# A change to a kernel

A Trainium2 kernel in raw Bass. Each change is traced through the code before it is run; then its result is given, and at the end why.

## The inputs

From the reference program:

~~~python
kernel_name = 'mk_adaln_ffn_d1_seqx_r4_e3015e'
_drawn_inputs = setup_inputs
def setup_inputs(seed: int=0):
    np.random.seed(seed)
    _w = jnp.asarray
    def _rec_inputs():
        import jax
        import jax.numpy as jnp
        _rk = jax.random.key(seed)
        x = -7.109e-05 + 0.9999 * jax.random.normal(jax.random.fold_in(_rk, 1), (64, 64, 1024), jnp.float32)
        _lenS = 64 - jax.random.randint(jax.random.fold_in(_rk, 7), (64,), 0, max(1, 64 // 4) + 1, jnp.int32)
        _lenS2 = 64 - jax.random.randint(jax.random.fold_in(_rk, 8), (64,), 0, max(1, 64 // 4) + 1, jnp.int32)
        itok_B_0_15 = jax.random.randint(jax.random.fold_in(_rk, 11), (64,), 0, 16, jnp.int32)
        return (x, itok_B_0_15)
    x, itok_B_0_15 = _rec_inputs()
    def _L0_cond_setup():
        import jax, jax.numpy as jnp
        import numpy as np
        NUM_CONDITIONS = 16
        IN_CH = 64
        OUT_CH = 64
        B = 64
        T = 1024
        key = jax.random.key(seed)
        k_x, k_w, k_c = jax.random.split(key, 3)
        x = jax.random.normal(k_x, (B, IN_CH, T), dtype=jnp.float32)
        bound = float(np.sqrt(6.0 / IN_CH))
        weights = jax.random.uniform(k_w, (NUM_CONDITIONS, IN_CH, OUT_CH), dtype=jnp.float32, minval=-bound, maxval=bound)
        condition = jax.random.randint(k_c, (B,), 0, NUM_CONDITIONS, dtype=jnp.int64)
        return {'x': x, 'weights': weights, 'condition': condition}
    _L0_cond_all = _L0_cond_setup()
    _L0_cond_in = {k: v for k, v in _L0_cond_all.items() if k in ('weights',)}
    del _L0_cond_all
    def _L0_ffn_setup():
        import jax, jax.numpy as jnp
        import numpy as np
        B, S, D_IN, D_OUT = (2, 512, 1024, 1024)
        E, K, R = (8, 2, 16)
        SCALING = 32.0 / 16.0
        key = jax.random.key(seed)
        ks = jax.random.split(key, 6)
        x = jax.random.normal(ks[0], (B, S, D_IN), dtype=jnp.float32)
        gate_w = jax.random.normal(ks[1], (E, D_IN), dtype=jnp.float32) * 0.02
        base_w = jax.random.normal(ks[2], (D_OUT, D_IN), dtype=jnp.float32) * 0.02
        base_b = jax.random.normal(ks[3], (D_OUT,), dtype=jnp.float32) * 0.02
        lora_A = jax.random.normal(ks[4], (E, R, D_IN), dtype=jnp.float32) * 0.02
        lora_B = jax.random.normal(ks[5], (E, D_OUT, R), dtype=jnp.float32) * 0.02
        return {'x': x, 'gate_w': gate_w, 'base_w': base_w, 'base_b': base_b, 'lora_A': lora_A, 'lora_B': lora_B}
    _L0_ffn_all = _L0_ffn_setup()
    _L0_ffn_in = {k: v for k, v in _L0_ffn_all.items() if k in ('gate_w', 'base_w', 'base_b', 'lora_A', 'lora_B')}
    del _L0_ffn_all
    return {'x': x, 'itok_B_0_15': itok_B_0_15, 'L0_cond_weights': _L0_cond_in['weights'], 'L0_ffn_gate_w': _L0_ffn_in['gate_w'], 'L0_ffn_base_w': _L0_ffn_in['base_w'], 'L0_ffn_base_b': _L0_ffn_in['base_b'], 'L0_ffn_lora_A': _L0_ffn_in['lora_A'], 'L0_ffn_lora_B': _L0_ffn_in['lora_B']}
def setup_inputs(seed=0):
    import zlib
    import numpy as np
    out = dict(_drawn_inputs(seed))
    spreads = {}
    factors = {'L0_ffn_base_b': 4.057}
    for name, (base, spread) in spreads.items():
        noise = np.random.default_rng([zlib.crc32(name.encode()), seed]).standard_normal(out[name].shape)
        drawn = base * np.exp(spread * noise) if base else spread * noise
        out[name] = jnp.asarray(drawn.astype(out[name].dtype))
    for name, factor in factors.items():
        out[name] = (out[name] * factor).astype(out[name].dtype)
    return out
~~~

## The kernel

This version passes the check below.

~~~python
from contextlib import ExitStack
import concourse.bass as bass
from concourse import mybir
ALU = mybir.AluOpType
ACT = mybir.ActivationFunctionType
F32 = mybir.dt.float32
F32R = mybir.dt.float32r
I32 = mybir.dt.int32
U32 = mybir.dt.uint32
AX_X = mybir.AxisListType.X
P = 128
TOP_K = 2
SCALING = 32.0 / 16.0
def adaln_ffn_kernel(
    nc: bass.Bass,
    x: bass.AP,
    condition: bass.AP,
    cond_w: bass.AP,
    proj_w: bass.AP,
    lora_b: bass.AP,
    base_b: bass.AP,
    out: bass.AP,
):
    B, CH, T = x.shape
    O = out.shape[2]
    ER = lora_b.shape[0]
    N = proj_w.shape[1]
    NE = N - O - ER
    RANK = ER // NE
    KT = T // P
    CONDITIONS = cond_w.shape[1] // CH
    PAIRS = B * CH // P
    HALF_K = KT // 2
    assert 2 * CH == P and ER == P and KT % 2 == 0 and PAIRS % 2 == 0 and O % 8 == 0
    BW = (N + 2) // 3 + (N + 2) // 3 % 2
    BANKS = [(0, BW), (BW, 2 * BW), (2 * BW, N)]
    TAIL = O - 2 * BW
    RANKS = (TAIL, TAIL + ER)
    GATES = (TAIL + ER, TAIL + ER + NE)
    STAGES = 4
    x_pairs = x.rearrange("(n two) c t -> n (two c) t", two=2)
    out_pairs = out.rearrange("(n two) c o -> n (two c) o", two=2)
    with ExitStack() as ctx:
        def sb(name, shape, dt):
            return ctx.enter_context(nc.sbuf_tensor(name, shape, dt))
        def sem(name):
            return ctx.enter_context(nc.semaphore(name))
        w_raw = sb("w_raw", [P, STAGES, N], F32)
        w_hi = sb("w_hi", [P, KT, N], F32R)
        w_lo = sb("w_lo", [P, KT, N], F32R)
        lb_raw = sb("lb_raw", [P, O], F32)
        lb_hi = sb("lb_hi", [P, O], F32R)
        lb_lo = sb("lb_lo", [P, O], F32R)
        bias = sb("bias", [P, O], F32)
        cw = sb("cw", [P, cond_w.shape[1]], F32)
        cond_sb = sb("cond_sb", [1, B], I32)
        ident = sb("ident", [P, P], F32)
        earlier = sb("earlier", [P, NE, NE], F32)
        x_sb = sb("x_sb", [P, 2, T], F32)
        w_pair = sb("w_pair", [P, 2, P], F32)
        y_hi = sb("y_hi", [P, 2, KT, P], F32R)
        y_lo = sb("y_lo", [P, 2, KT, P], F32R)
        res = sb("res", [P, 2, O], F32)
        logits_sb = sb("logits_sb", [P, NE], F32)
        top = sb("top", [P, 1], F32)
        below = sb("below", [P, NE], F32)
        exps = sb("exps", [P, NE], F32)
        greater = sb("greater", [P, NE, NE], F32)
        ties = sb("ties", [P, NE, NE], F32)
        rank = sb("rank", [P, NE], F32)
        chosen = sb("chosen", [P, NE], F32)
        sum_exps = sb("sum_exps", [P, 1], F32)
        scale = sb("scale", [P, 1], F32)
        gate = sb("gate", [P, NE], F32)
        low = sb("low", [P, ER], F32)
        lowT_hi = sb("lowT_hi", [P, P], F32R)
        lowT_lo = sb("lowT_lo", [P, P], F32R)
        acc = ctx.enter_context(nc.psum_tensor("acc", [P, 2, 3, 512], F32))
        mixed = ctx.enter_context(nc.psum_tensor("mixed", [P, 2, 512], F32))
        cond_in = sem("cond_in")
        cw_in = sem("cw_in")
        w_in = [sem(f"w_in{i}") for i in range(STAGES)]
        lb_in = sem("lb_in")
        bias_in = sem("bias_in")
        w_hi_ready = sem("w_hi_ready")
        w_ready = sem("w_ready")
        lb_hi_ready = sem("lb_hi_ready")
        lb_ready = sem("lb_ready")
        w_pair_zero = sem("w_pair_zero")
        ident_zero = sem("ident_zero")
        consts_ready = sem("consts_ready")
        x_in = [sem("x_in0"), sem("x_in1")]
        stored = [sem("stored0"), sem("stored1")]
        sel_ready = sem("sel_ready")
        mix_done = sem("mix_done")
        y_hi_ready = sem("y_hi_ready")
        y_ready = sem("y_ready")
        proj_done = sem("proj_done")
        logits_ready = sem("logits_ready")
        top_ready = sem("top_ready")
        below_ready = sem("below_ready")
        exp_ready = sem("exp_ready")
        compared = sem("compared")
        ties_ready = sem("ties_ready")
        ahead_ready = sem("ahead_ready")
        rank_ready = sem("rank_ready")
        chosen_ready = sem("chosen_ready")
        sum_exps_ready = sem("sum_exps_ready")
        scale_ready = sem("scale_ready")
        gate_ready = sem("gate_ready")
        low_ready = sem("low_ready")
        lowT_done = sem("lowT_done")
        lowT_hi_ready = sem("lowT_hi_ready")
        lowT_ready = sem("lowT_ready")
        lora_done = sem("lora_done")
        sum_ready = sem("sum_ready")
        res_ready = sem("res_ready")
        block = ctx.enter_context(nc.Block())
        LOOPS = (PAIRS - 4) // 2
        @block.sync
        def _(sp):
            sp.dma_start(cond_sb[:, :], condition).then_inc(cond_in, 16)
            for half in range(2):
                sp.dma_start(cw[half * CH:(half + 1) * CH, :], cond_w).then_inc(cw_in, 16)
            def load_x(j, c):
                sp.dma_start(x_sb[:, c % 2, :], x_pairs[2 * j + c]).then_inc(x_in[c % 2], 16)
            load_x(0, 0)
            for k in range(KT):
                if k >= STAGES:
                    sp.wait_ge(w_hi_ready, k - STAGES + 1)
                    sp.wait_ge(w_ready, k - STAGES + 1)
                sp.dma_start(w_raw[:, k % STAGES, :], proj_w[k * P:(k + 1) * P, :]).then_inc(w_in[k % STAGES], 16)
                if k == 0:
                    load_x(0, 1)
            sp.dma_start(bias[:, :], base_b.partition_broadcast(P)).then_inc(bias_in, 16)
            sp.dma_start(lb_raw[:, :], lora_b).then_inc(lb_in, 16)
            def step(j, c, first=False, last=False):
                s = 2 * j + c
                if not last:
                    mixed_halves = 2 * s + 2 if type(j) is int else sp.snap(2 * s + 2)
                    sp.wait_ge(sum_ready, s + 1)
                    sp.wait_ge(mix_done, mixed_halves)
                    load_x(j, c + 2)
                if not first:
                    store(j, c - 1)
            def store(j, c):
                sp.wait_ge(res_ready, 2 * j + c + 1)
                sp.dma_start(out_pairs[2 * j + c], res[:, c % 2, :]).then_inc(stored[c % 2], 16)
            step(0, 0, first=True)
            step(0, 1)
            with sp.Fori(0, LOOPS) as j:
                for u in (2, 3):
                    step(j, u)
            for s in (PAIRS - 2, PAIRS - 1):
                step(0, s, last=True)
            store(0, PAIRS - 1)
            for i in range(2):
                sp.wait_ge(stored[i], 16 * (PAIRS // 2))
        @block.gpsimd
        def _(pool):
            nc.gpsimd.memset(w_pair[:, :, :], 0.0).then_inc(w_pair_zero, 1)
            nc.gpsimd.memset(ident[:, :], 0.0).then_inc(ident_zero, 1)
            nc.gpsimd.memset(earlier[:, :, :], 0.0).then_inc(ident_zero, 1)
            pool.wait_ge(ident_zero, 2)
            for e in range(1, NE):
                nc.gpsimd.memset(earlier[:, e, 0:e], 1.0).then_inc(consts_ready, 1)
            nc.gpsimd.affine_select(out=ident[:, :], in_=ident[:, :], compare_op=ALU.not_equal, fill=1.0, base=0,
                                    pattern=[[-1, P]], channel_multiplier=1).then_inc(consts_ready, 1)
            def select(j, c):
                if c >= 2:
                    pool.wait_ge(mix_done, 2 * (2 * j + c) - 2)
                pool.wait_ge(sum_ready, 2 * j + c - 1) if c >= 2 else pool.wait_ge(consts_ready, NE)
                for b in range(2):
                    if b == 1 or c == 1:
                        pool.wait_ge(sel_ready, 2 * (2 * j + c) + b)
                    half = slice(b * CH, (b + 1) * CH)
                    cond = pool.value_load(cond_sb[0:1, bass.ds(4 * j + 2 * c + b, 1)], min_val=0,
                                           max_val=CONDITIONS - 1)
                    nc.gpsimd.tensor_copy(w_pair[half, c % 2, half], cw[half, bass.ds(cond * CH, CH)]) \
                        .then_inc(sel_ready, 1)
            def add_bias(j, c):
                if c >= 2:
                    pool.wait_ge(stored[c % 2], 16 * (j + c // 2))
                pool.wait_ge(x_in[c % 2], 16 * (j + c // 2 + 1))
                pool.wait_ge(sel_ready, 2 * min(PAIRS, 2 * j + c + 2) if type(j) is int else 2 * (2 * j + c + 2))
                nc.gpsimd.tensor_tensor(res[:, c % 2, :], x_sb[:, c % 2, :], bias[:, :], ALU.add).then_inc(sum_ready, 1)
            pool.wait_ge(cond_in, 16)
            pool.wait_ge(cw_in, 32)
            pool.wait_ge(w_pair_zero, 1)
            select(0, 0)
            select(0, 1)
            pool.wait_ge(bias_in, 16)
            add_bias(0, 0)
            select(0, 2)
            add_bias(0, 1)
            select(0, 3)
            with pool.Fori(0, LOOPS) as j:
                for u in (2, 3):
                    add_bias(j, u)
                    select(j, u + 2)
            add_bias(0, PAIRS - 2)
            add_bias(0, PAIRS - 1)
        @block.scalar
        def _(act):
            def y_high(j, c):
                if c >= 2:
                    act.wait_ge(proj_done, 2 * j + c - 1)
                for h in range(2):
                    act.wait_ge(mix_done, 2 * (2 * j + c) + h + 1)
                    nc.scalar.copy(y_hi[:, c % 2, h * HALF_K:(h + 1) * HALF_K, :],
                                   mixed[:, h, :].rearrange("p (k m) -> p k m", m=P)).then_inc(y_hi_ready, 1)
            def gate_exp(j, c):
                act.wait_ge(below_ready, 2 * j + c + 1)
                nc.scalar.activation(exps[:, :], below[:, :], ACT.Exp).then_inc(exp_ready, 1)
            def lowT_high(j, c):
                act.wait_ge(lowT_done, 2 * j + c + 1)
                if c >= 1:
                    act.wait_ge(lora_done, 2 * j + c)
                nc.scalar.copy(lowT_hi[:, :], mixed[:, 0, 0:P]).then_inc(lowT_hi_ready, 1)
            y_high(0, 0)
            for k in range(KT):
                act.wait_ge(w_in[k % STAGES], 16 * (k // STAGES + 1))
                nc.scalar.copy(w_hi[:, k, :], w_raw[:, k % STAGES, :]).then_inc(w_hi_ready, 1)
            act.wait_ge(lb_in, 16)
            nc.scalar.copy(lb_hi[:, :], lb_raw[:, :]).then_inc(lb_hi_ready, 1)
            def step(j, c, first=False, last=False):
                if not first:
                    gate_exp(j, c - 1)
                    lowT_high(j, c - 1)
                if not last:
                    y_high(j, c + 1)
            step(0, 0, first=True)
            step(0, 1)
            with act.Fori(0, LOOPS) as j:
                for u in (2, 3):
                    step(j, u)
            step(0, PAIRS - 2)
            step(0, PAIRS - 1, last=True)
            gate_exp(0, PAIRS - 1)
            lowT_high(0, PAIRS - 1)
        @block.vector
        def _(dve):
            def y_low(j, c):
                for h in range(2):
                    dve.wait_ge(y_hi_ready, 2 * (2 * j + c) + h + 1)
                    ks = slice(h * HALF_K, (h + 1) * HALF_K)
                    nc.vector.tensor_tensor(y_lo[:, c % 2, ks, :], mixed[:, h, :].rearrange("p (k m) -> p k m", m=P),
                                            y_hi[:, c % 2, ks, :].bitcast(F32), ALU.subtract).then_inc(y_ready, 1)
            def gating(j, c):
                n = 2 * j + c + 1
                logits = logits_sb[:, :]
                here = logits.unsqueeze(2).broadcast_to([P, NE, NE])
                other = logits.unsqueeze(1).broadcast_to([P, NE, NE])
                dve.wait_ge(proj_done, n)
                nc.vector.tensor_copy(logits_sb[:, :], acc[:, c % 2, 2, GATES[0]:GATES[1]]).then_inc(logits_ready, 1)
                dve.wait_ge(logits_ready, n)
                nc.vector.reduce_max(top[:, :], logits, AX_X).then_inc(top_ready, 1)
                nc.vector.tensor_tensor(ties[:, :, :], other, here, ALU.is_equal).then_inc(compared, 1)
                dve.wait_ge(top_ready, n)
                nc.vector.tensor_scalar(below[:, :], logits, top[:, :], None, ALU.subtract).then_inc(below_ready, 1)
                nc.vector.tensor_tensor(greater[:, :, :], other, here, ALU.is_gt).then_inc(compared, 1)
                dve.wait_ge(compared, 2 * n)
                nc.vector.tensor_tensor(ties[:, :, :], ties[:, :, :], earlier[:, :, :], ALU.mult) \
                    .then_inc(ties_ready, 1)
                dve.wait_ge(ties_ready, n)
                nc.vector.tensor_tensor(greater[:, :, :], greater[:, :, :], ties[:, :, :], ALU.add) \
                    .then_inc(ahead_ready, 1)
                dve.wait_ge(ahead_ready, n)
                nc.vector.reduce_sum(rank[:, :], greater[:, :, :], AX_X).then_inc(rank_ready, 1)
                dve.wait_ge(rank_ready, n)
                dve.wait_ge(exp_ready, n)
                nc.vector.scalar_tensor_tensor(out=chosen[:, :], in0=rank[:, :], scalar=float(TOP_K), in1=exps[:, :],
                                               op0=ALU.is_lt, op1=ALU.mult).then_inc(chosen_ready, 1)
                dve.wait_ge(chosen_ready, n)
                nc.vector.reduce_sum(sum_exps[:, :], chosen[:, :], AX_X).then_inc(sum_exps_ready, 1)
                dve.wait_ge(sum_exps_ready, n)
                nc.vector.reciprocal(scale[:, :], sum_exps[:, :]).then_inc(scale_ready, 1)
                dve.wait_ge(scale_ready, n)
                nc.vector.tensor_scalar(gate[:, :], chosen[:, :], scale[:, :], SCALING, ALU.mult, ALU.mult) \
                    .then_inc(gate_ready, 1)
                dve.wait_ge(gate_ready, n)
                if c >= 1:
                    dve.wait_ge(lowT_done, n - 1)
                nc.vector.tensor_tensor(low[:, :].rearrange("p (e r) -> p e r", r=RANK),
                                        acc[:, c % 2, 2, RANKS[0]:RANKS[1]].rearrange("p (e r) -> p e r", r=RANK),
                                        gate[:, :].unsqueeze(2).broadcast_to([P, NE, RANK]), ALU.mult) \
                    .then_inc(low_ready, 1)
            def lowT_low(j, c):
                n = 2 * j + c + 1
                dve.wait_ge(lowT_hi_ready, n)
                nc.vector.tensor_tensor(lowT_lo[:, :], mixed[:, 0, 0:P], lowT_hi[:, :].bitcast(F32), ALU.subtract) \
                    .then_inc(lowT_ready, 1)
            def finish(j, c):
                n = 2 * j + c + 1
                dve.wait_ge(lora_done, n)
                dve.wait_ge(sum_ready, n)
                wide = res[:, c % 2, 0:2 * BW].rearrange("p (b m) -> p b m", b=2)
                nc.vector.tensor_tensor(wide, acc[:, c % 2, 0:2, 0:BW], wide, ALU.add)
                tail = res[:, c % 2, 2 * BW:O]
                nc.vector.tensor_tensor(tail, acc[:, c % 2, 2, 0:TAIL], tail, ALU.add).then_inc(res_ready, 1)
            y_low(0, 0)
            for k in range(KT):
                dve.wait_ge(w_hi_ready, k + 1)
                nc.vector.tensor_tensor(w_lo[:, k, :], w_raw[:, k % STAGES, :], w_hi[:, k, :].bitcast(F32),
                                        ALU.subtract).then_inc(w_ready, 1)
            dve.wait_ge(lb_hi_ready, 1)
            nc.vector.tensor_tensor(lb_lo[:, :], lb_raw[:, :], lb_hi[:, :].bitcast(F32), ALU.subtract) \
                .then_inc(lb_ready, 1)
            dve.wait_ge(consts_ready, NE)
            def step(j, c, first=False, last=False):
                if not first:
                    gating(j, c - 1)
                    lowT_low(j, c - 1)
                if not last:
                    y_low(j, c + 1)
                if not first:
                    finish(j, c - 1)
            step(0, 0, first=True)
            step(0, 1)
            with dve.Fori(0, LOOPS) as j:
                for u in (2, 3):
                    step(j, u)
            step(0, PAIRS - 2)
            step(0, PAIRS - 1, last=True)
            gating(0, PAIRS - 1)
            lowT_low(0, PAIRS - 1)
            finish(0, PAIRS - 1)
        @block.tensor
        def _(pe):
            def project(c, k):
                for part, stationary in ((0, y_hi), (1, y_lo)):
                    for b, (lo, hi) in enumerate(BANKS):
                        for moving in (w_hi, w_lo)[:2 - part]:
                            last = nc.tensor.matmul(acc[:, c % 2, b, 0:hi - lo], stationary[:, c % 2, k, :],
                                                    moving[:, k, lo:hi],
                                                    start=(k == 0 and part == 0 and moving is w_hi),
                                                    stop=(k == KT - 1 and part == 1))
                return last
            def mix(j, c, h):
                pair = 2 * j + c
                if h == 0:
                    pe.wait_ge(x_in[c % 2], 16 * (j + c // 2 + 1))
                    pe.wait_ge(sel_ready, 2 * pair + 2)
                for k in range(HALF_K):
                    t = (h * HALF_K + k) * P
                    last = nc.tensor.matmul(mixed[:, h, k * P:(k + 1) * P], x_sb[:, c % 2, t:t + P],
                                            w_pair[:, c % 2, :], start=True, stop=True)
                last.then_inc(mix_done, 1)
            def transpose_low(j, c):
                pe.wait_ge(low_ready, 2 * j + c + 1)
                nc.tensor.transpose(mixed[:, 0, 0:P], low[:, :], ident[:, :]).then_inc(lowT_done, 1)
            def experts(j, c):
                pe.wait_ge(lowT_ready, 2 * j + c + 1)
                for part, stationary in ((0, lowT_hi), (1, lowT_lo)):
                    for b, (lo, hi) in enumerate(BANKS):
                        hi = min(hi, O)
                        for moving in (lb_hi, lb_lo)[:2 - part]:
                            last = nc.tensor.matmul(acc[:, c % 2, b, 0:hi - lo], stationary[:, :], moving[:, lo:hi],
                                                    start=False, stop=(part == 1), skip_group_check=True)
                last.then_inc(lora_done, 1)
            def step(j, c, first=False, last=False):
                s = 2 * j + c
                if c >= 2:
                    pe.wait_ge(res_ready, s - 1)
                for k in range(KT):
                    if k % HALF_K == 0:
                        pe.wait_ge(y_ready, 2 * s + k // HALF_K + 1)
                    if first:
                        pe.wait_ge(w_ready, k + 1)
                    done = project(c, k)
                    if k == KT - 1:
                        done.then_inc(proj_done, 1)
                    if k == 2 and not first:
                        transpose_low(j, c - 1)
                    if k == 3 and not last:
                        if not first:
                            pe.wait_ge(lowT_ready, s)
                        mix(j, c + 1, 0)
                    if k == 4 and not last:
                        mix(j, c + 1, 1)
                    if k == 5 and not first:
                        experts(j, c - 1)
            pe.wait_ge(consts_ready, NE)
            mix(0, 0, 0)
            mix(0, 0, 1)
            step(0, 0, first=True)
            pe.wait_ge(lb_ready, 1)
            step(0, 1)
            with pe.Fori(0, LOOPS) as j:
                for u in (2, 3):
                    step(j, u)
            step(0, PAIRS - 2)
            step(0, PAIRS - 1, last=True)
            transpose_low(0, PAIRS - 1)
            experts(0, PAIRS - 1)
def kernel(**inputs):
    import numpy as np
    import concourse.bacc as bacc
    from concourse.bass_utils import run_bass_kernel_spmd
    x = np.ascontiguousarray(inputs["x"])
    lora_a = np.asarray(inputs["L0_ffn_lora_A"])
    E, R, T = lora_a.shape
    base_w = np.asarray(inputs["L0_ffn_base_w"])
    cond_w = np.asarray(inputs["L0_cond_weights"])
    arrays = {
        "x": x,
        "condition": np.ascontiguousarray(inputs["itok_B_0_15"]).reshape(1, -1),
        "cond_w": np.ascontiguousarray(cond_w.transpose(1, 0, 2)).reshape(cond_w.shape[1], -1),
        "proj_w": np.ascontiguousarray(np.concatenate(
            [base_w, lora_a.reshape(E * R, T), np.asarray(inputs["L0_ffn_gate_w"])]).T),
        "lora_b": np.ascontiguousarray(np.asarray(inputs["L0_ffn_lora_B"]).transpose(0, 2, 1)).reshape(E * R, -1),
        "base_b": np.ascontiguousarray(inputs["L0_ffn_base_b"]),
    }
    nc = bacc.Bacc("TRN2", target_bir_lowering=False, num_devices=1)
    args = [nc.dram_tensor(f"in_{name}", a.shape, mybir.dt.from_np(a.dtype), kind="ExternalInput").ap()
            for name, a in arrays.items()]
    shape = (x.shape[0], x.shape[1], base_w.shape[0])
    out = nc.dram_tensor("out", shape, mybir.dt.float32, kind="ExternalOutput").ap()
    adaln_ffn_kernel(nc, *args, out)
    r = run_bass_kernel_spmd(nc, [{f"in_{name}": a for name, a in arrays.items()}], core_ids=[0])
    return r.results[0]["out"]
~~~

## The check

Each version is built for the chip and then run in the instruction-level simulator with its race detector on. The run must end, and the outputs must be finite and agree with the reference within bounds. A version can fail by a data race, a semaphore race, a deadlock, NaN or inf, wrong values, a read of memory that it has not written, or a refusal by the build. The simulator fills memory that was never written with NaN and refuses most reads of bytes that still belong to an earlier tile.

## Change 1, to the kernel above

~~~diff
--- before.py
+++ after.py
@@ -343,8 +343,10 @@
                     pe.wait_ge(sel_ready, 2 * pair + 2)
                 for k in range(HALF_K):
                     t = (h * HALF_K + k) * P
-                    last = nc.tensor.matmul(mixed[:, h, k * P:(k + 1) * P], x_sb[:, c % 2, t:t + P],
-                                            w_pair[:, c % 2, :], start=True, stop=True)
+                    for b in range(2):
+                        half = slice(b * CH, (b + 1) * CH)
+                        last = nc.tensor.matmul(mixed[:, b, h*256+k * CH:h*256+(k + 1) * CH], x_sb[half, c % 2, t:t + P],
+                                            w_pair[half, c % 2, half], start=True, stop=True)
                 last.then_inc(mix_done, 1)
             def transpose_low(j, c):
                 pe.wait_ge(low_ready, 2 * j + c + 1)
~~~

### Trace

1. The diff has one hunk, inside `mix`.
 - The single matmul per `k`, with K=128, becomes two, b=0 and b=1.
 - Output moves from `mixed[:, h, k*P:(k+1)*P]` to `mixed[:, b, h*256+k*CH : h*256+(k+1)*CH]`: the PSUM bank is now chosen by `b`, and the columns by `h` and `k`.
 - Operands become `x_sb[half, c % 2, t:t + P]` and `w_pair[half, c % 2, half]`.
 - `last.then_inc(mix_done, 1)` stays once per call, now on the b=1 matmul of k=3. No reader of `mixed` is altered.

2. Are shapes and bounds legal? CH=64, P=128, KT=8, HALF_K=4. The stationary operand is [64,128], the moving operand [64,64], the output [128,64]. For h=0, k=0..3 covers columns 0..255; for h=1, 256..511. Every output is 256 bytes per partition inside one 2 KiB bank. Start partitions are 0 and 64, with both operands on the same half. Legal, and in bounds.

3. Can the two row tiles collide? b=0 uses array rows 0..63 and b=1 uses rows 64..127. The Trainium skill's PSUM page says different row tiles may not write one bank at once. Here b=0 always writes bank 0 and b=1 bank 1 of `mixed`, so each bank gets one row tile within `mix`. Each product is complete in one matmul with `start=True`, so a cleared written bit elsewhere in the bank costs no partial sum.

4. Does one increment on b=1 cover b=0? The Trainium skill's TensorE page states that matmuls start and complete in program order, even across packed tiles. `mix_done` therefore means both halves of that call have landed.

5. Are the zero blocks of `w_pair` still needed? Only diagonal blocks are read: `w_pair[0:64, ., 0:64]` and `w_pair[64:128, ., 64:128]`. These are what `select` writes before `sel_ready` reaches 2*pair+2. That operand is safe.

6. What does a reader see after the first call? PE runs `mix(0, 0, 0)`, then `mix(0, 0, 1)` with no wait on any reader: the waits in `mix` sit under `if h == 0`. After the first call `mix_done`=1, with bank 0 columns 0..255 and bank 1 columns 0..255 written.
 ACT in `y_high(0, 0)`, h=0, does `act.wait_ge(mix_done, 2 * (2 * j + c) + h + 1)`, which is 1, then copies `mixed[:, h, :]`, all 512 columns of bank 0.
 Columns 256..511 of bank 0 are written by `mix(0, 0, 1)`, b=0: k=0 writes 256..319, k=3 writes 448..511. Does anything order these against the ACT copy? ACT waits for 1, not 2, and PE does not wait for `y_hi_ready` or `y_ready` between the calls. Nothing does. This is a same-byte write/read conflict, and also two engines in one bank and quadrant. Before the change, h=1 wrote bank 1 only, which kept it apart.

7. Does DVE have the same exposure? `y_low(0, 0)`, h=0, waits for `y_hi_ready` 1 and reads `mixed[:, 0, :]`. It has no wait for `mix_done` 2 either, so it is also unordered with the b=0 writes of the second call.

8. A middle trip, s=10: `mix(j, c + 1, 0)` at k=3 raises `mix_done` to 23 for pair 11. ACT then waits for 2*11+0+1=23 and reads all of bank 0. At k=4 PE waits only for `y_ready` 2*10+2=22, which belongs to pair 10, then writes bank 0 columns 256..511. The race repeats for every pair.

9. Does the h=0 call, now writing bank 1 at k=3, overtake the previous pair's reads of bank 1? For s≥1, PE waits for `lowT_ready` s; on DVE `lowT_low(s-1)` follows both halves of `y_low(s)`, whose reads follow ACT's copies. For s=0, `w_ready` 4 at k=3 comes after `y_low(0, 0)` in the strict-FIFO DVE queue. That place closes.

10. Would the values be right if timing were kind? Readers view bank h as `(k m)` with m=128, so block q of bank 0 goes to `y_hi[:, slot, q, :]`. The block now holds batch half 0 for time tiles 2q and 2q+1, while `project` treats it as tile q for both halves. The projection would pair time rows with wrong `w_hi` rows. In addition, an early copy on the first pair can take columns 256..511 before anything has written them.

11. Weighing: the unordered access of bank 0 between the second `mix` call on PE and the h=0 reads on ACT and DVE holds on every schedule and is met at the first pair. The unwritten read depends on timing at that same access, and the misplaced layout would show only in the final output. The forecast is that the race detector reports PE's write of `mixed` against ACT's copy.

Verdict before the run: it fails with a data race (chance of passing: 2 in 100).

### Result

The version failed with a data race.

~~~text
PsumBankConflict: PSUM bank conflict (core 0): Activation READ(mixed) and the earlier PE WRITE(mixed) both use PSUM bank 6, partitions 0-31, and nothing orders them: the earlier instruction is PE instruction #9 and engine Activation is only synchronized with PE instructions through #8.
Prior Instruction I-854 :  PE Matmult out=[dt.float32@mixed_set+256:[[1024, 128], [1, 64]]] in=[dt.float32@w_pair_set:[[256, 64], [1, 64]], dt.float32@x_sb_set+512:[[2048, 64], [1, 128]]] start_tensor_calc=True stop_tensor_calc=True tile_size=(64, 128) tile_position=(0, 0) 
Current Instruction I-471 : ACT TensorCopy wait:S[mix_done]>=1 out=[dt.float32r@y_hi_set:[[2048, 128], [1, 512]]] in=[dt.float32@mixed_set:[[1024, 128], [1, 512]]]  update:S[y_hi_ready]++1
~~~

## Trying a fix

Step 6 found it: PE #9, `mixed+256`, opens `mix(0, 0, 1)`, b=0, against ACT's 512-column copy after `mix_done`>=1. Step 10's layout must go too. Each reader needs count 2*pair+2 and batch-half addressing; PE then needs both `y_ready` increments before k=0.

~~~diff
--- before.py
+++ after.py
@@ -207,7 +207,7 @@
                     act.wait_ge(proj_done, 2 * j + c - 1)
                 for h in range(2):
-                    act.wait_ge(mix_done, 2 * (2 * j + c) + h + 1)
-                    nc.scalar.copy(y_hi[:, c % 2, h * HALF_K:(h + 1) * HALF_K, :],
-                                   mixed[:, h, :].rearrange("p (k m) -> p k m", m=P)).then_inc(y_hi_ready, 1)
+                    act.wait_ge(mix_done, 2 * (2 * j + c) + 2)
+                    nc.scalar.copy(y_hi[:, c % 2, :, h * CH:(h + 1) * CH],
+                                   mixed[:, h, :].rearrange("p (k m) -> p k m", m=CH)).then_inc(y_hi_ready, 1)
             def gate_exp(j, c):
                 act.wait_ge(below_ready, 2 * j + c + 1)
@@ -244,7 +244,7 @@
                 for h in range(2):
                     dve.wait_ge(y_hi_ready, 2 * (2 * j + c) + h + 1)
-                    ks = slice(h * HALF_K, (h + 1) * HALF_K)
-                    nc.vector.tensor_tensor(y_lo[:, c % 2, ks, :], mixed[:, h, :].rearrange("p (k m) -> p k m", m=P),
-                                            y_hi[:, c % 2, ks, :].bitcast(F32), ALU.subtract).then_inc(y_ready, 1)
+                    ms = slice(h * CH, (h + 1) * CH)
+                    nc.vector.tensor_tensor(y_lo[:, c % 2, :, ms], mixed[:, h, :].rearrange("p (k m) -> p k m", m=CH),
+                                            y_hi[:, c % 2, :, ms].bitcast(F32), ALU.subtract).then_inc(y_ready, 1)
             def gating(j, c):
                 n = 2 * j + c + 1
@@ -366,6 +366,6 @@
                     pe.wait_ge(res_ready, s - 1)
                 for k in range(KT):
-                    if k % HALF_K == 0:
-                        pe.wait_ge(y_ready, 2 * s + k // HALF_K + 1)
+                    if k == 0:
+                        pe.wait_ge(y_ready, 2 * s + 2)
                     if first:
                         pe.wait_ge(w_ready, k + 1)
~~~

ACT and DVE read a bank only after both `mix` calls, and each bank's eight 64-column blocks go to one batch half of `y_hi` and `y_lo`. The wait at k=0 covers all readers of pair s before `mix` for s+1 writes, and its producers need only step s-1, so no cycle appears. ACT and DVE still take different banks or an ordered one. The remaining risk is `bitcast` on a strided slice. Chance of passing: 90 in 100.

The patched version passed the check.

The run confirms that the three patched hunks pass together; neither the retimed waits nor the new layout was tested alone, and the patched version was not run on a chip. The patch cures the fault and keeps the row tiles. It gives up copying one half while the other is mixed, and projecting k=0..3 before the second `y_ready`. Odd `mix_done` counts now serve no wait, so one increment per pair would also do if every count waited for on `mix_done` were halved.

## Why change 1 failed

The deciding rule is in the Trainium skill's PSUM page: two engines may not use one bank and quadrant at once, whichever columns they touch. Before the change, h chose both the bank that `mix` wrote and the bank that a reader took, so a count of 2*pair+h+1 meant that bank h was finished, and the second call left bank 0 alone. After it, b chooses the bank that `mix` writes, so each call writes half of both banks.

The changed version is also faulty on a chip: an overlap raises `PSUM_COLLISION` and can corrupt the read, and the block layout is wrong on any timing (not run).

The trace in hindsight. The forecast was right about the failure and about the pair of accesses reported. Step 6 decided it. Steps 8 and 9 hold on a recount: pair 11 needs `mix_done` 23 while PE at k=4 has waited only for `y_ready` 22, and `w_ready` 4 at k=3 does order the first call for s=0. The result settles only that the bank conflict is reported first. The DVE exposure of step 7 and the unwritten columns and wrong layout of step 10 were not reported by a run; the code supports them, and the patched version has none of the three.

To carry over. When a change makes a different index choose the PSUM bank a producer writes, recheck for every partial increment that all that the reader takes is written, and that the producer's next call either stays out of that bank and quadrant or is ordered after the read. Check too that the readers' rearrangement still matches the new block order.
